# A change to a kernel

A Trainium2 kernel in Tile for eight cores. Each change is traced through the code before it is run; then its result is given, and at the end why.

## The inputs

From the reference program:

~~~python
kernel_name = 'mk_adaln_d1_jaxref_r4_68db62'
~~~

The reference program's inputs, by name, type and shape, before any split over the cores:

~~~text
L0_attn_x: bfloat16 [8, 512, 256]
L0_attn_wq: bfloat16 [256, 256]
L0_attn_wk: bfloat16 [256, 256]
L0_attn_wv: bfloat16 [256, 256]
L0_attn_wgq: bfloat16 [256, 128]
L0_attn_wgk: bfloat16 [256, 128]
L0_attn_wgv: bfloat16 [256, 128]
L0_attn_r_out_w: bfloat16 [128, 256]
L0_attn_gate_local_w: bfloat16 [16, 16]
L0_attn_gate_remote_w: bfloat16 [16, 16]
L0_attn_w_out: bfloat16 [256, 256]
L0_ffn_gate_w: bfloat16 [16, 256]
L0_ffn_w1: bfloat16 [16, 256, 1024]
L0_ffn_w2: bfloat16 [16, 1024, 256]
L0_c: bfloat16 [8, 256]
L0_wmod: bfloat16 [256, 1536]
~~~

## The kernel

This version passes the check below.

~~~python
import numpy as np
import ml_dtypes
from concourse import mybir, bass
from concourse.libnrt import TRN2_NUM_CORES_PER_NODE, PhysicalAddress, get_dma_mask_from_physical, logical_to_physical_core_id
NODE = TRN2_NUM_CORES_PER_NODE
G = [list(range(8))]
BF = mybir.dt.bfloat16
F32 = mybir.dt.float32
I16 = mybir.dt.int16
ALU = mybir.AluOpType
ACTF = mybir.ActivationFunctionType
AX = mybir.AxisListType
CAP = 64
LIMIT = 320.0
NEG = -1.0e9
def input_shard_spec():
    m = ("core_a", "core_b", "hbm")
    return {"L0_attn_x": (m, None, None), "L0_c": (m, None)}
def _consts():
    p = np.arange(128)
    ident = np.eye(128)
    ones = np.ones((128, 128))
    tri = (p[:, None] <= p[None, :]).astype(np.float64)
    j, i = np.arange(128)[:, None], np.arange(64)[None, :]
    base = (j > i) & (j <= i + 64)
    mask1 = np.where(base, 0.0, NEG)
    mask0 = np.where(base & (j >= 64), 0.0, NEG)
    lat, s = (p % 64)[:, None], np.arange(512)[None, :]
    lmask = np.where(lat <= s // 8, 0.0, NEG)
    bm8 = (p[:, None] // 16 == np.arange(8)[None, :]).astype(np.float64)
    gmc = (p[:, None, None] // 16 == (2 * np.arange(4)[None, None, :] + np.arange(2)[None, :, None])).astype(np.float64).reshape(128, 8)
    pool = (p[:, None] // 8 == np.arange(16)[None, :]) * 0.125
    e1024 = np.broadcast_to((1024.0 * np.arange(16))[None, None, :], (128, 4, 16)).reshape(128, 64)
    cb = np.concatenate([ident, mask0, mask1, pool, bm8, gmc, tri, ones, e1024, lmask], axis=1)
    par = (((p[:, None] // 16) % 2) == np.arange(2)[None, :]).astype(np.float64)
    half = ((p[:, None] // 64) == np.arange(2)[None, :]).astype(np.float64)
    e64 = np.broadcast_to((1024.0 * np.arange(16) + 1.0)[None, None, :], (128, 4, 16)).reshape(128, 64)
    sc = 1024.0 * (2 * np.arange(8)[None, :] + p[:, None] // 64) + p[:, None] % 64 + 1.0
    cf = np.concatenate([par, half, e64, sc], axis=1)
    return cb.astype(ml_dtypes.bfloat16), cf.astype(np.float32)
def _iota():
    e2, d, s = np.meshgrid(np.arange(2), np.arange(8), np.arange(64), indexing="ij")
    return (1024 * (2 * d + e2) + s + 1).reshape(1, 1024).astype(np.int16)
def kernel(tc, ins, outs):
    nc = tc.nc
    out = outs[0]
    V, S, P, T = nc.vector, nc.scalar, nc.gpsimd, nc.tensor
    x_d, c_d, wmod_d = ins["L0_attn_x"], ins["L0_c"], ins["L0_wmod"]
    cb_np, cf_np = _consts()
    cb_d = nc.inline_tensor(cb_np, name="cbtab")
    cf_d = nc.inline_tensor(cf_np, name="cftab")
    io_d = nc.inline_tensor(_iota(), name="iotab")
    rk_d = nc.inline_tensor(np.tril(np.ones((8, 8)), -1).astype(np.float32), name="rktab")
    idf_d = nc.inline_tensor(np.concatenate([np.eye(128), np.ones((128, 128))], axis=1).astype(np.float32), name="idftab")
    with (
        tc.sbuf_pool(name="sb", bufs=1) as sb,
        tc.sbuf_pool(name="wk", bufs=3) as wk,
        tc.psum_pool(name="ps", bufs=1) as ps,
        nc.allow_non_contiguous_dma(reason="small column loads"),
    ):
        def psS():
            return ps.tile([128, 512], F32, name="psS", tag="s", bufs=4)
        def psM():
            return ps.tile([128, 512], F32, name="psM", tag="m", bufs=2)
        def psO():
            return ps.tile([128, 512], F32, name="psO", tag="o", bufs=1)
        def psX(shape=(128, 512), dt=F32):
            return ps.tile(list(shape), dt, name="psX", tag="x", bufs=1)
        nhalf = sb.tile([128, 2], F32, name="nhalf")
        V.memset(nhalf[:], -0.5)
        dum = sb.tile([128, 1], F32, name="dum")
        V.memset(dum[:], 0.0)
        wz = sb.tile([128, 512], BF, name="wz")
        V.memset(wz[:], 0.0)
        S.activation(dum[:], dum[:], ACTF.Tanh)
        def warm(n, lhsT, rhs):
            pw = psX()
            for _ in range(n):
                last = T.matmul(pw[:], lhsT=lhsT, rhs=rhs, start=True, stop=True)
            return last
        warm(9, wz[:, 0:128], wz[:])
        x_sb = sb.tile([128, 4, 256], BF, name="x_sb")
        x_v = x_d[0].rearrange("(i p) d -> p i d", p=128)
        nc.sync.dma_start(out=x_sb[:, 0:2], in_=x_v[:, 0:2])
        nc.sync.dma_start(out=x_sb[:, 2:4], in_=x_v[:, 2:4])
        c_col = sb.tile([128, 2], BF, name="c_col")
        nc.scalar.dma_start(out=c_col[:], in_=c_d[0].rearrange("(k p) -> p k", p=128))
        cbt = sb.tile([128, cb_np.shape[1]], BF, name="cbt")
        nc.scalar.dma_start(out=cbt[:, 0:288], in_=cb_d[:, 0:288])
        wmod = sb.tile([128, 2, 1536], BF, name="wmod")
        wmod_v = wmod_d.rearrange("(k p) c -> p k c", p=128)
        nc.sync.dma_start(out=wmod[:, :, 0:512], in_=wmod_v[:, :, 0:512])
        def loadw(name, src, n, eng=nc.sync):
            t = sb.tile([128, 2, n], BF, name=name)
            eng.dma_start(out=t[:], in_=src.rearrange("(k p) c -> p k c", p=128))
            return t
        wq = loadw("wq", ins["L0_attn_wq"], 256)
        wkk = loadw("wkk", ins["L0_attn_wk"], 256)
        cft = sb.tile([128, cf_np.shape[1]], F32, name="cft")
        nc.scalar.dma_start(out=cft[:], in_=cf_d[:, :])
        wv = loadw("wv", ins["L0_attn_wv"], 256)
        wgk = loadw("wgk", ins["L0_attn_wgk"], 128)
        wgq = loadw("wgq", ins["L0_attn_wgq"], 128)
        wgv = loadw("wgv", ins["L0_attn_wgv"], 128)
        gcol = sb.tile([128, 2, 2], BF, name="gcol")
        for gi, gn in enumerate(("L0_attn_gate_local_w", "L0_attn_gate_remote_w")):
            P.dma_start(out=gcol[:, gi, :], in_=ins[gn].rearrange("(a j) d -> (j d) a", a=2))
        P.dma_start(out=cbt[:, 288:], in_=cb_d[:, 288:])
        nc.sync.dma_start(out=wmod[:, :, 512:1536], in_=wmod_v[:, :, 512:1536])
        gw_sb = sb.tile([16, 256], BF, name="gw_sb")
        nc.sync.dma_start(out=gw_sb[:], in_=ins["L0_ffn_gate_w"][:, :])
        wo = sb.tile([128, 2, 256], BF, name="wo")
        for e in range(2):
            nc.sync.dma_start(out=wo[:, e, :], in_=ins["L0_attn_w_out"].rearrange("(g e d) c -> e g d c", e=2, d=16)[e])
        rout = sb.tile([128, 256], BF, name="rout")
        nc.sync.dma_start(out=rout[:], in_=ins["L0_attn_r_out_w"][:, :])
        pid = nc.sync.partition_id()
        iota = sb.tile([128, 1024], I16, name="iota")
        nc.sync.dma_start(out=iota[:], in_=io_d[:, :].to_broadcast([128, 1024]))
        rkm = sb.tile([128, 8], F32, name="rkm")
        nc.sync.dma_start(out=rkm[:], in_=rk_d[bass.ds(pid, 1), :].to_broadcast([128, 8]))
        w1 = sb.tile([128, 2, 2, 1024], BF, name="w1")
        w2 = sb.tile([128, 2, 8, 256], BF, name="w2")
        for e in range(2):
            nc.sync.dma_start(out=w1[:, e], in_=ins["L0_ffn_w1"].rearrange("e (k p) h -> e p k h", p=128)[bass.ds(pid * 2 + e, 1)].rearrange("o p k h -> p (o k) h"))
            nc.sync.dma_start(out=w2[:, e], in_=ins["L0_ffn_w2"].rearrange("e (m p) d -> e p m d", p=128)[bass.ds(pid * 2 + e, 1)].rearrange("o p m d -> p (o m) d"))
        idf = sb.tile([128, 256], F32, name="idf")
        nc.sync.dma_start(out=idf[:], in_=idf_d[:, :])
        o = 0
        def seg(n):
            nonlocal o
            r = cbt[:, o:o + n]
            o += n
            return r
        ident, mask01, poolm, bm8, gmc = seg(128), seg(128), seg(16), seg(8), seg(8)
        tri, onesb, e1024, lmask = seg(128), seg(128), seg(64), seg(512)
        mask1 = mask01[:, 64:128]
        par, half, e1p1, slotcol = cft[:, 0:2], cft[:, 2:4], cft[:, 4:68], cft[:, 68:76]
        hT = sb.tile([128, 2, 576], BF, name="hT")
        V.memset(hT[:, :, 0:64], 0.0)
        KT = sb.tile([128, 2, 576], BF, name="KT")
        V.memset(KT[:, :, 0:64], 0.0)
        Vx = sb.tile([128, 8, 16, 17], BF, name="Vx")
        V.memset(Vx[:, :, :, 16:17], 1.0)
        GVb = sb.tile([128, 4, 2, 17], BF, name="GVb")
        for u in range(2):
            V.memset(GVb[64 * u:64 * u + 64, :, u, 16:17], 1.0)
            V.memset(GVb[64 * u:64 * u + 64, :, 1 - u, 16:17], 0.0)
        def ln_stats(mv, i, src):
            st = wk.tile([128, 6], F32, name="st")
            V.bn_stats(out=st[:], in_=src)
            V.bn_aggr(out=mv[:, i, :], in_=st[:])
        def rstd(mv, rs, lo, hi):
            ve = wk.tile([128, 2], F32, name="ve")
            V.tensor_scalar_add(ve[:, 0:hi - lo], mv[:, lo:hi, 1], 1e-5)
            return P.tensor_tensor(out=rs[:, lo:hi], in0=ve[:, 0:hi - lo], in1=nhalf[:, 0:hi - lo], op=ALU.pow)
        mv1 = sb.tile([128, 4, 2], F32, name="mv1")
        rs1 = sb.tile([128, 4], F32, name="rs1")
        n1 = sb.tile([128, 4, 256], BF, name="n1")
        for u in range(2):
            for i in (2 * u, 2 * u + 1):
                ln_stats(mv1, i, x_sb[:, i, :])
            last_pow = rstd(mv1, rs1, 2 * u, 2 * u + 2)
        for i in range(4):
            lastn = V.tensor_scalar(out=n1[:, i, :], in0=x_sb[:, i, :], scalar1=mv1[:, i, 0:1], scalar2=rs1[:, i:i + 1], op0=ALU.subtract, op1=ALU.mult)
        recvf = [sb.tile([128, 8, 256], BF, name=f"recvf{i}") for i in range(4)]
        with tc.issue_after(last_pow.ins):
            for i in range(4):
                P.memset(recvf[i][:].rearrange("p a b -> p (a b)").bitcast(F32), 0.0)
        sil = sb.tile([128, 2], F32, name="sil")
        S.activation(sil[:], c_col[:], ACTF.Tanh, scale=0.5)
        scol = sb.tile([128, 2], BF, name="scol")
        V.scalar_tensor_tensor(out=sil[:], in0=sil[:], scalar=1.0, in1=c_col[:], op0=ALU.add, op1=ALU.mult)
        V.tensor_scalar_mul(scol[:], sil[:], 0.5)
        modp = psM()
        for idx in range(4):
            for k in range(2):
                lastm = T.matmul(modp[:, idx:idx + 1], lhsT=wmod[:, k, idx * 128:(idx + 1) * 128], rhs=scol[:, k:k + 1], start=(k == 0), stop=(k == 1))
        modc = sb.tile([128, 4], F32, name="modc")
        with tc.issue_after(lastn.ins):
            V.tensor_copy(modc[:, 0:2], modp[:, 0:2])
            V.tensor_scalar_add(modc[:, 2:4], modp[:, 2:4], 1.0)
        with tc.issue_after(lastm.ins):
            warm(3, wz[:, 0:128], wz[:])
        xtp = psX((128, 1024), BF)
        xT = sb.tile([128, 2, 512], BF, name="xT")
        for k in range(2):
            for i in range(4):
                T.transpose(xtp[:, k * 512 + i * 128:k * 512 + (i + 1) * 128], x_sb[:, i, k * 128:(k + 1) * 128], ident)
        S.copy(xT[:].rearrange("p a b -> p (a b)"), xtp[:])
        tps = [ps.tile([128, 512], BF, name="tp", tag="m", bufs=2) for _ in range(2)]
        for i in range(4):
            for c in range(2):
                lastt = T.transpose(tps[c][:, i * 128:(i + 1) * 128], n1[:, i, c * 128:(c + 1) * 128], ident)
        with tc.issue_after(lastt.ins):
            warm(2, wz[:, 0:128], wz[:])
        V.tensor_scalar(out=hT[:, 0, 64:576], in0=tps[0][:], scalar1=modc[:, 2:3], scalar2=modc[:, 0:1], op0=ALU.mult, op1=ALU.add)
        S.activation(hT[:, 1, 64:576], tps[1][:], ACTF.Identity, scale=modc[:, 3:4], bias=modc[:, 1:2])
        QT = sb.tile([128, 2, 512], BF, name="QT")
        Qp = sb.tile([128, 2, 2, 512], BF, name="Qp")
        for a in range(2):
            pq, pk = psS(), psS()
            for k in range(2):
                T.matmul(pq[:], lhsT=wq[:, k, a * 128:(a + 1) * 128], rhs=hT[:, k, 64:576], start=(k == 0), stop=(k == 1))
            S.copy(QT[:, a, :], pq[:])
            for k in range(2):
                T.matmul(pk[:], lhsT=wkk[:, k, a * 128:(a + 1) * 128], rhs=hT[:, k, 64:576], start=(k == 0), stop=(k == 1))
            if a:
                S.copy(KT[:, a, 64:576], pk[:])
            else:
                V.tensor_copy(KT[:, a, 64:576], pk[:])
            for s in range(2):
                V.tensor_scalar(out=Qp[:, a, s, :], in0=QT[:, a, :], scalar1=par[:, s:s + 1], scalar2=None, op0=ALU.mult)
        def vproj(n2):
            pv = psM()
            for h in range(2):
                n = 2 * n2 + h
                for k in range(2):
                    T.matmul(pv[:, h * 256:(h + 1) * 256], lhsT=hT[:, k, n * 64:n * 64 + 128], rhs=wv[:, k, :], start=(k == 0), stop=(k == 1))
            src = pv[:].rearrange("p (n h d) -> p n h d", n=2, d=16)
            dst = Vx[:, 2 * n2:2 * n2 + 2, :, 0:16]
            if n2 % 2 == 0:
                V.tensor_copy(dst, src)
            else:
                S.copy(dst, src)
        pts = {n: [] for n in range(4)}
        def scores(n2, rp):
            sps = [psS(), psS()]
            for u in range(2):
                msk_ap = mask01.rearrange("p (n q) -> p n q", n=2).unsqueeze(2).to_broadcast([128, 2, 4, 64]) if n2 == 0 else mask1.unsqueeze(1).to_broadcast([128, 8, 64])
                T.matmul(sps[u][:], lhsT=ident, rhs=msk_ap, start=True, stop=False)
            for cc in range(4):
                n, a = 2 * n2 + cc // 2, cc % 2
                for u in range(2):
                    r = 2 * rp + u
                    rr = slice(32 * r, 32 * r + 32)
                    T.matmul(sps[u][:, cc * 128:(cc + 1) * 128], lhsT=KT[rr, a, n * 64:n * 64 + 128], rhs=Qp[rr, a, :, n * 64:(n + 1) * 64], start=False, stop=(cc == 3), tile_position=(32 * r, 0))
            for u in range(2):
                pt = wk.tile([128, 2, 2, 2, 64], BF, name="pt", bufs=16)
                S.activation(pt[:].rearrange("p n a s q -> p (n a s q)"), sps[u][:], ACTF.Exp, scale=0.25)
                pts[n2].append(pt)
        def t64(nm, dt=F32):
            return sb.tile([128, 4, 16], dt, name=nm)
        def b16(ap, n=4):
            return ap.unsqueeze(2).to_broadcast([128, n, 16])
        ONb = sb.tile([128, 8, 128], BF, name="ONb")
        lrec = sb.tile([128, 8, 8], F32, name="lrec")
        lgt = sb.tile([128, 8, 8], F32, name="lgt")
        LRT = sb.tile([128, 2, 512], BF, name="LRT")
        x2 = sb.tile([128, 4, 256], F32, name="x2")
        mv2 = sb.tile([128, 4, 2], F32, name="mv2")
        rs2 = sb.tile([128, 4], F32, name="rs2")
        nmr = sb.tile([128, 4], F32, name="nmr")
        n2t = sb.tile([128, 4, 256], BF, name="n2t")
        lg, sl = t64("lg"), t64("sl")
        msk = t64("msk", BF)
        mx = sb.tile([128, 4], F32, name="mx")
        slot = sb.tile([128, 4], F32, name="slot")
        oh = [sb.tile([128, 4, 512], BF, name=f"oh{s}") for s in range(2)]
        def pv_norm(n2):
            po = psO()
            pov = po[:, 0:272].rearrange("p (n j x) -> p n j x", n=2, j=8)
            for r in range(4):
                for u in range(2):
                    for a in range(2):
                        aj = a * 4 + r
                        for s in range(2):
                            T.matmul(pov[s * 64:(s + 1) * 64, u, aj, :], lhsT=pts[n2][r][:, u, a, s, :], rhs=Vx[:, 2 * n2 + u, 2 * aj + s, :], start=True, stop=True)
            sl2 = slice(2 * n2, 2 * n2 + 2)
            V.reciprocal(lrec[:, sl2, :], pov[:, :, :, 16])
            V.tensor_mul(lgt[:, sl2, :], lrec[:, sl2, :], TG[:, 0, sl2, :])
            V.tensor_mul(ONb[:, sl2, :].rearrange("p n (j d) -> p n j d", d=16), pov[:, :, :, 0:16], lgt[:, sl2, :].unsqueeze(3).to_broadcast([128, 2, 8, 16]))
        GwC = sb.tile([128, 2, 2, 2, 4], BF, name="GwC")
        for gi in range(2):
            for a in range(2):
                V.tensor_scalar(out=GwC[:, a, :, gi, :], in0=gmc.rearrange("p (s j) -> p s j", s=2), scalar1=gcol[:, gi, a:a + 1], scalar2=None, op0=ALU.mult)
        php = psO()
        for i in range(4):
            for c in range(2):
                T.matmul(php[:, c * 64 + i * 16:c * 64 + i * 16 + 16], lhsT=n1[:, i, c * 128:(c + 1) * 128], rhs=poolm, start=True, stop=True)
        hp = sb.tile([128, 2, 64], BF, name="hp")
        for c in range(2):
            V.tensor_scalar(out=hp[:, c], in0=php[:, c * 64:c * 64 + 64], scalar1=modc[:, 2 + c:3 + c], scalar2=modc[:, c:c + 1], op0=ALU.mult, op1=ALU.add)
        plcs = {}
        def post_a(i):
            tok = slice(i * 128, (i + 1) * 128)
            tpl = psX() if i in (0, 3) else psS()
            for u in range(2):
                T.matmul(tpl[:, u * 128:(u + 1) * 128], lhsT=ONb[:, 2 * i + u, :], rhs=ident, start=True, stop=False)
                T.matmul(tpl[:, u * 128:(u + 1) * 128], lhsT=RRg[:, 2 * i + u, :], rhs=ident, start=False, stop=True)
            S.copy(LRT[:, :, tok].rearrange("p e (n q) -> p n e q", n=2), tpl[:, 0:256].rearrange("p (n e q) -> p n e q", n=2, e=2))
            px = psX() if i in (0, 3) else psS()
            for e in range(2):
                T.matmul(px[:, 0:256], lhsT=LRT[:, e, tok], rhs=wop[:, e, :], start=(e == 0), stop=False)
            T.matmul(px[:, 0:256], lhsT=ident, rhs=x_sb[:, i, :], start=False, stop=True)
            plc = plcs[i] = psM()
            for k in range(2):
                for hl in range(2):
                    T.matmul(plc[:, 32:48], lhsT=xT[:, k, tok], rhs=gwh[:, k, hl, :], start=(k == 0 and hl == 0), stop=False)
            for e in range(2):
                for hl in range(2):
                    T.matmul(plc[:, 32:48], lhsT=LRT[:, e, tok], rhs=WW[:, e, hl, :], start=False, stop=(e == 1 and hl == 1))
            ln_stats(mv2, i, px[:, 0:256])
            rstd(mv2, rs2, i, i + 1)
            S.copy(x2[:, i, :], px[:, 0:256])
            V.scalar_tensor_tensor(out=nmr[:, i:i + 1], in0=mv2[:, i, 0:1], scalar=-1.0, in1=rs2[:, i:i + 1], op0=ALU.mult, op1=ALU.mult)
            S.activation(n2t[:, i, :], x2[:, i, :], ACTF.Identity, scale=rs2[:, i:i + 1], bias=nmr[:, i:i + 1])
        def post_b(i):
            plc = plcs[i]
            V.scalar_tensor_tensor(out=lg[:, i, :], in0=plc[:, 32:48], scalar=rs2[:, i:i + 1], in1=csb[:], op0=ALU.mult, op1=ALU.add)
            V.reduce_max(out=mx[:, i:i + 1], in_=lg[:, i, :], axis=AX.X)
            V.tensor_scalar(out=msk[:, i, :], in0=lg[:, i, :], scalar1=mx[:, i:i + 1], scalar2=None, op0=ALU.is_ge)
            T.matmul(plc[:, 0:16], lhsT=ident, rhs=e1024[:, 0:16], start=True, stop=False)
            for i2 in range(i):
                T.matmul(plc[:, 0:16], lhsT=onesb, rhs=msk[:, i2, :], start=False, stop=False)
            T.matmul(plc[:, 0:16], lhsT=tri, rhs=msk[:, i, :], start=False, stop=True)
            V.tensor_mul(sl[:, i, :], plc[:, 0:16], msk[:, i, :])
            V.reduce_sum(out=slot[:, i:i + 1], in_=sl[:, i, :], axis=AX.X)
            for s in range(2):
                V.tensor_scalar(out=oh[s][:, i, :], in0=iota[:, s * 512:(s + 1) * 512], scalar1=slot[:, i:i + 1], scalar2=None, op0=ALU.is_equal)
        with tc.manual_schedule(engines={mybir.EngineType.PE}):
            GQT = sb.tile([128, 512], BF, name="GQT")
            pg = psM()
            for k in range(2):
                T.matmul(pg[:], lhsT=wgq[:, k, :], rhs=hT[:, k, 64:576], start=(k == 0), stop=(k == 1))
            S.copy(GQT[:], pg[:])
            pgk = psO()
            for k in range(2):
                T.matmul(pgk[:, 0:64], lhsT=wgk[:, k, :], rhs=hp[:, k, :], start=(k == 0), stop=(k == 1))
            for u in range(2):
                for k in range(2):
                    T.matmul(pgk[64 * u:64 * u + 64, 128:256], lhsT=hp[:, k, :], rhs=wgv[:, k, :], start=(k == 0), stop=(k == 1))
            GKb = sb.tile([128, 2, 64], BF, name="GKb")
            for u in range(2):
                V.tensor_scalar(out=GKb[:, u, :], in0=pgk[:, 0:64], scalar1=par[:, u:u + 1], scalar2=None, op0=ALU.mult)
            for u in range(2):
                V.tensor_scalar(out=GVb[:, :, u, 0:16], in0=pgk[:, 128:256].rearrange("p (q u d) -> p q u d", u=2, d=16)[:, :, u, :], scalar1=half[:, u:u + 1], scalar2=None, op0=ALU.mult)
            vproj(0)
            scores(0, 0)
            scores(0, 1)
            pgt = psX()
            pgt5 = pgt[:, 0:128].rearrange("p (g n a j) -> p g n a j", g=2, n=8, a=2)
            for n in range(8):
                for a in range(2):
                    for s in range(2):
                        T.matmul(pgt5[s * 64:(s + 1) * 64, :, n, a, :], lhsT=QT[:, a, n * 64:(n + 1) * 64], rhs=GwC[:, a, s], start=True, stop=True)
            TG = sb.tile([128, 2, 8, 8], F32, name="TG")
            S.activation(TG[:].rearrange("p g n j -> p (g n j)"), pgt[:, 0:128], ACTF.Tanh, scale=0.5)
            V.tensor_scalar_add(TG[:], TG[:], 1.0)
            modp2 = pgt[:, 128:136]
            for idx in range(6):
                cc0 = (512, 640, 768, 896, 1024, 1152)[idx]
                for k in range(2):
                    T.matmul(modp2[:, idx:idx + 1], lhsT=wmod[:, k, cc0:cc0 + 128], rhs=scol[:, k:k + 1], start=(k == 0), stop=(k == 1))
            modd = sb.tile([128, 6], F32, name="modd")
            V.tensor_copy(modd[:, 0:4], modp2[:, 0:4])
            V.tensor_scalar_add(modd[:, 4:6], modp2[:, 4:6], 1.0)
            sbc, cbc = modd[:, 2:4], modd[:, 4:6]
            scb = sb.tile([128, 2, 128], BF, name="scb")
            V.tensor_copy(scb[:], scol[:].unsqueeze(2).to_broadcast([128, 2, 128]))
            gac = sb.tile([128, 2], F32, name="gac")
            sg2 = sb.tile([128, 2], F32, name="sg2")
            ab2 = sb.tile([128, 2], F32, name="ab2")
            V.scalar_tensor_tensor(out=ab2[:], in0=modd[:, 0:2], scalar=-1.0, in1=modd[:, 0:2], op0=ALU.mult, op1=ALU.max)
            V.tensor_scalar(out=sg2[:], in0=modd[:, 0:2], scalar1=0.0, scalar2=0.5, op0=ALU.is_ge, op1=ALU.subtract)
            V.scalar_tensor_tensor(out=gac[:], in0=ab2[:], scalar=0.25, in1=sg2[:], op0=ALU.max, op1=ALU.mult)
            vproj(1)
            pgg = psX()
            for k in range(2):
                T.matmul(pgg[:, 0:256], lhsT=scb[:, k, :], rhs=wmod[:, k, 512:768], start=(k == 0), stop=(k == 1))
            for k in range(2):
                T.matmul(pgg[:, 256:512], lhsT=scb[:, k, :], rhs=wmod[:, k, 1280:1536], start=(k == 0), stop=(k == 1))
            pgs = sb.tile([128, 512], F32, name="pgs")
            S.copy(pgs[:], pgg[:])
            gg = sb.tile([128, 512], F32, name="gg")
            S.activation(gg[:], pgg[:], ACTF.Abs)
            sgg = sb.tile([128, 512], F32, name="sgg")
            def guard(lo, hi):
                P.tensor_scalar(out=gg[:, lo:hi], in0=gg[:, lo:hi], scalar1=0.25, scalar2=None, op0=ALU.max)
                P.tensor_scalar(out=sgg[:, lo:hi], in0=pgs[:, lo:hi], scalar1=0.0, scalar2=0.5, op0=ALU.is_ge, op1=ALU.subtract)
                P.tensor_mul(gg[:, lo:hi], gg[:, lo:hi], sgg[:, lo:hi])
            wop = sb.tile([128, 2, 256], BF, name="wop")
            guard(0, 256)
            for e in range(2):
                P.tensor_mul(wop[:, e, :], wo[:, e, :], gg[:, 0:256])
            RP = sb.tile([128, 4, 512], BF, name="RP")
            rsp = [psS() for _ in range(4)]
            for q in range(4):
                T.matmul(rsp[q][:], lhsT=ident, rhs=lmask, start=True, stop=False)
            for q in range(4):
                rr = slice(32 * q, 32 * q + 32)
                T.matmul(rsp[q][:], lhsT=GKb[rr].rearrange("p u l -> p (u l)"), rhs=GQT[rr, :], start=False, stop=True, tile_position=(32 * q, 0))
            for q in range(4):
                S.activation(RP[:, q, :], rsp[q][:], ACTF.Exp, scale=0.25)
            gwp = psX((128, 1024), BF)
            for k in range(2):
                T.transpose(gwp[:, k * 16:(k + 1) * 16], gw_sb[:, k * 128:(k + 1) * 128], ident[0:16, 0:16])
            gwf = sb.tile([128, 2, 16], F32, name="gwf")
            gwgf = sb.tile([128, 2, 16], F32, name="gwgf")
            gwr = sb.tile([128, 2, 3, 16], BF, name="gwr")
            gwh = sb.tile([128, 2, 2, 16], BF, name="gwh")
            gwg = sb.tile([128, 2, 2, 16], BF, name="gwg")
            for k in range(2):
                V.tensor_scalar(out=gwf[:, k, :], in0=gwp[:, k * 16:(k + 1) * 16], scalar1=cbc[:, k:k + 1], scalar2=None, op0=ALU.mult)
                V.tensor_scalar(out=gwr[:, k, 2, :], in0=gwp[:, k * 16:(k + 1) * 16], scalar1=sbc[:, k:k + 1], scalar2=None, op0=ALU.mult)
            V.tensor_copy(gwr[:, :, 0, :], gwf[:])
            V.tensor_sub(gwr[:, :, 1, :], gwf[:], gwr[:, :, 0, :])
            woT = sb.tile([128, 2, 2, 128], BF, name="woT")
            for e in range(2):
                for k in range(2):
                    T.transpose(gwp[:, 512 + (e * 2 + k) * 128:512 + (e * 2 + k + 1) * 128], wo[:, e, k * 128:(k + 1) * 128], ident)
            V.tensor_copy(woT[:].rearrange("p e k c -> p (e k c)"), gwp[:, 512:1024])
            scores(1, 0)
            pv_norm(0)
            remt = sb.tile([128, 4, 128], BF, name="remt")
            rrec = sb.tile([128, 4, 8], F32, name="rrec")
            for u in range(2):
                prm = psM()
                for i in range(2):
                    for q in range(4):
                        T.matmul(prm[:, i * 136 + q * 34:i * 136 + q * 34 + 34], lhsT=RP[:, q, (2 * u + i) * 128:(2 * u + i + 1) * 128], rhs=GVb[:, q].rearrange("p h x -> p (h x)"), start=True, stop=True)
                prv = prm[:, 0:272].rearrange("p (i h x) -> p i h x", i=2, h=8)
                V.reciprocal(rrec[:, 2 * u:2 * u + 2, :], prv[:, :, :, 16])
                V.tensor_mul(remt[:, 2 * u:2 * u + 2, :].rearrange("p i (h d) -> p i h d", d=16), prv[:, :, :, 0:16], rrec[:, 2 * u:2 * u + 2, :].unsqueeze(3).to_broadcast([128, 2, 8, 16]))
            scores(1, 1)
            pcs = psX()
            for k in range(2):
                for hl in range(2):
                    T.matmul(pcs[:, 0:16], lhsT=onesb, rhs=gwr[:, k, hl, :], start=(k == 0 and hl == 0), stop=(k == 1 and hl == 1))
            for k in range(2):
                T.matmul(pcs[:, 16:32], lhsT=onesb, rhs=gwr[:, k, 2, :], start=(k == 0), stop=(k == 1))
            csb = sb.tile([128, 16], F32, name="csb")
            V.tensor_copy(csb[:], pcs[:, 16:32])
            V.scalar_tensor_tensor(out=gwf[:], in0=pcs[:, 0:16].unsqueeze(1).to_broadcast([128, 2, 16]), scalar=-1.0 / 256.0, in1=gwf[:], op0=ALU.mult, op1=ALU.add)
            for k in range(2):
                V.tensor_scalar(out=gwgf[:, k, :], in0=gwf[:, k, :], scalar1=gac[:, k:k + 1], scalar2=None, op0=ALU.mult)
            V.tensor_copy(gwh[:, :, 0, :], gwf[:])
            V.tensor_sub(gwh[:, :, 1, :], gwf[:], gwh[:, :, 0, :])
            V.tensor_copy(gwg[:, :, 0, :], gwgf[:])
            V.tensor_sub(gwg[:, :, 1, :], gwgf[:], gwg[:, :, 0, :])
            prt = ps.tile([128, 512], BF, name="prt", tag="m", bufs=2)
            for i in range(4):
                T.transpose(prt[:, i * 128:(i + 1) * 128], remt[:, i, :], ident)
            remL = sb.tile([128, 512], BF, name="remL")
            V.tensor_copy(remL[:], prt[:])
            scores(2, 0)
            vproj(2)
            pv_norm(1)
            routp = sb.tile([128, 2, 128], BF, name="routp")
            P.tensor_copy(routp[:].rearrange("p e (g d) -> p e g d", d=16), rout[:].rearrange("p (g e d) -> p e g d", e=2, d=16))
            RRg = sb.tile([128, 8, 128], BF, name="RRg")
            for u in range(2):
                pr = psM()
                for n4 in range(4):
                    n = 4 * u + n4
                    for s in range(2):
                        T.matmul(pr[s * 64:(s + 1) * 64, n4 * 128:(n4 + 1) * 128], lhsT=remL[:, n * 64:(n + 1) * 64], rhs=routp[:, s, :], start=True, stop=True)
                V.tensor_mul(RRg[:, 4 * u:4 * u + 4].rearrange("p n (j d) -> p n j d", d=16), pr[:].rearrange("p (n j d) -> p n j d", n=4, d=16), TG[:, 1, 4 * u:4 * u + 4, :].unsqueeze(3).to_broadcast([128, 4, 8, 16]))
            pww = pcs[:, 64:128]
            for e in range(2):
                for k in range(2):
                    for hl in range(2):
                        T.matmul(pww[:, e * 16:(e + 1) * 16], lhsT=woT[:, e, k, :], rhs=gwg[:, k, hl, :], start=(k == 0 and hl == 0), stop=(k == 1 and hl == 1))
            WW = sb.tile([128, 2, 2, 16], BF, name="WW")
            pww3 = pww[:, 0:32].rearrange("p (e c) -> p e c", e=2)
            V.tensor_copy(WW[:, :, 0, :], pww3)
            V.tensor_sub(WW[:, :, 1, :], pww3, WW[:, :, 0, :])
            scores(2, 1)
            vproj(3)
            scores(3, 0)
            post_a(0)
            pv_norm(2)
            scores(3, 1)
        post_a(1)
        post_b(0)
        pv_norm(3)
        post_a(2)
        post_b(1)
        post_a(3)
        post_b(2)
        post_b(3)
        pds = [[psS() for c in range(2)] for e in range(2)]
        for i in range(4):
            for e in range(2):
                for c in range(2):
                    lastd = T.matmul(pds[e][c][:], lhsT=n2t[:, i, c * 128:(c + 1) * 128], rhs=oh[e][:, i, :], start=(i == 0), stop=(i == 3))
        recvh = [sb.tile([128, 8, 2, 64], BF, name=f"recvh{e}") for e in range(2)]
        sendh = [sb.tile([128, 8, 2, 64], BF, name=f"sendh{e}") for e in range(2)]
        for e in range(2):
            for c in range(2):
                dst = sendh[e][:, :, c, :]
                src = pds[e][c][:].rearrange("p (r x) -> p r x", r=8)
                if c == 0:
                    lastv = V.tensor_scalar(out=dst, in0=src, scalar1=cbc[:, c:c + 1], scalar2=sbc[:, c:c + 1], op0=ALU.mult, op1=ALU.add)
                else:
                    S.activation(dst, src, ACTF.Identity, scale=cbc[:, c:c + 1], bias=sbc[:, c:c + 1])
        with tc.issue_after(lastd.ins):
            warm(8, wz[:, 0:128], wz[:])
        pct = psX()
        for i in range(4):
            T.matmul(pct[:, 0:16], lhsT=onesb, rhs=msk[:, i, :], start=(i == 0), stop=(i == 3))
        cnt = sb.tile([128, 16], F32, name="cnt")
        S.copy(cnt[:], pct[:, 0:16])
        ex = t64("ex")
        V.tensor_sub(lg[:], lg[:], b16(mx[:]))
        S.activation(ex[:], lg[:], ACTF.Exp)
        cnta = sb.tile([128, 8, 16], F32, name="cnta")
        recvo = sb.tile([128, 8, 256], BF, name="recvo")
        with tc.collective(replica_groups=G, shared_outs=[recvh[0][:], recvh[1][:], cnta[:], recvo[:]] + [t[:] for t in recvf], sems=9) as cc:
            sem = cc.sems
            incs = []
            for e in range(2):
                incs.append(cc.remote_dma_broadcast_einops(recvh[e][:].rearrange("p r c x -> p r (c x)"), sendh[e][:].rearrange("p r c x -> p r (c x)"), remote_sem=sem[1 + e], rearrange="R p S f -> S p R f"))
            inc_c = cc.remote_dma_broadcast_einops(cnta[:], cnt[:], remote_sem=sem[0], repeat="R p f -> S p R f")
            for e in range(2):
                cc.wait_inc(sem[1 + e], incs[e], acquire=[recvh[e][:]])
            cc.wait_inc(sem[0], inc_c, acquire=[cnta[:]])
            guard(256, 512)
            gbh = gg[:, 256:512]
            hid = [sb.tile([128, 8, 512], BF, name=f"hid{e}") for e in range(2)]
            sendo = sb.tile([128, 8, 256], BF, name="sendo")
            inco = []
            for e in range(2):
                for m in range(8):
                    ph = psS()
                    for k in range(2):
                        T.matmul(ph[:], lhsT=w1[:, e, k, m * 128:(m + 1) * 128], rhs=recvh[e][:, :, k, :], start=(k == 0), stop=(k == 1))
                    if m % 2 and e == 1:
                        V.tensor_scalar_max(hid[e][:, m, :], ph[:], 0.0)
                    else:
                        S.activation(hid[e][:, m, :], ph[:], ACTF.Relu)
                for t in range(4):
                    pe = psM()
                    for m in range(8):
                        T.matmul(pe[:, 0:256], lhsT=hid[e][:, m, t * 128:(t + 1) * 128], rhs=w2[:, e, m, :], start=(m == 0), stop=(m == 7))
                    S.copy(sendo[e * 64:(e + 1) * 64, 2 * t, :], pe[0:64, 0:256])
                    V.tensor_copy(sendo[e * 64:(e + 1) * 64, 2 * t + 1, :], pe[64:128, 0:256])
                inco.append(cc.remote_dma_broadcast_einops(recvo[e * 64:(e + 1) * 64], sendo[e * 64:(e + 1) * 64], remote_sem=sem[3 + e], rearrange="R p S f -> S p R f"))
                if e == 0:
                    with tc.issue_after(lastv.ins):
                        diag = sb.tile([128, 4, 128], F32, name="diag")
                        for i in range(4):
                            V.tensor_scalar(out=diag[:, i, :], in0=idf[:, 0:128], scalar1=slot[:, i:i + 1], scalar2=None, op0=ALU.mult)
                        psr = psX()
                        T.matmul(psr[:], lhsT=idf[:, 128:256], rhs=diag[:].rearrange("p i t -> p (i t)"), start=True, stop=True)
                        sr = sb.tile([128, 512], I16, name="sr")
                        V.tensor_copy(sr[:], psr[:])
                        cT = sb.tile([128, 8, 512], BF, name="cT")
                        for kt in range(8):
                            V.tensor_scalar(out=cT[:, kt, :], in0=sr[:], scalar1=slotcol[:, kt:kt + 1], scalar2=None, op0=ALU.is_equal)
                        prob = sb.tile([128, 4], F32, name="prob")
                        V.reduce_sum(out=prob[:], in_=ex[:], axis=AX.X)
                        V.reciprocal(prob[:], prob[:])
                        offm = sb.tile([128, 8, 16], F32, name="offm")
                        V.tensor_mul(offm[:], cnta[:], rkm[:].unsqueeze(2).to_broadcast([128, 8, 16]))
                        offs = sb.tile([128, 16], F32, name="offs")
                        V.reduce_sum(out=offs[:], in_=offm[:].rearrange("p r e -> p e r"), axis=AX.X)
                        V.tensor_sub(offs[:], offs[:], e1p1[:, 0:16])
                        kp = t64("kp")
                        V.tensor_mul(kp[:], msk[:], offs[:].unsqueeze(1).to_broadcast([128, 4, 16]))
                        keep = sb.tile([128, 4], F32, name="keep")
                        V.reduce_sum(out=keep[:], in_=kp[:], axis=AX.X)
                        V.tensor_add(keep[:], keep[:], slot[:])
                        V.tensor_scalar(out=keep[:], in0=keep[:], scalar1=LIMIT, scalar2=2.0, op0=ALU.is_lt, op1=ALU.mult)
                        wgt = sb.tile([128, 4], F32, name="wgt")
                        V.tensor_mul(wgt[:], keep[:], prob[:])
            for e in range(2):
                cc.wait_inc(sem[3 + e], inco[e], acquire=[recvo[e * 64:(e + 1) * 64]])
            fin = [sb.tile([128, 256], BF, name=f"fin{i}") for i in range(4)]
            for i in range(4):
                py = psS()
                for kt in range(8):
                    T.matmul(py[:, 0:256], lhsT=cT[:, kt, i * 128:(i + 1) * 128], rhs=recvo[:, kt, :], start=(kt == 0), stop=(kt == 7))
                tmp = wk.tile([128, 256], F32, name="tmp")
                V.scalar_tensor_tensor(out=tmp[:], in0=py[:, 0:256], scalar=wgt[:, i:i + 1], in1=gbh, op0=ALU.mult, op1=ALU.mult)
                V.tensor_add(fin[i][:], tmp[:], x2[:, i, :])
            for i in range(4):
                for arm in tc.SwitchCoreId([mybir.EngineType.Pool], n=256):
                    me = arm.logical % 8
                    base = arm.logical - me
                    phys = logical_to_physical_core_id(base, arm.node_id_4, trn_type="TRN2")
                    pa = PhysicalAddress.from_phys(phys)
                    mask = get_dma_mask_from_physical(int(arm) % NODE, phys)
                    cc.remote_dma(recvf[i][:, me, :], fin[i][:], remote_sem=sem[5 + i], pid=pa.pnc, routing_id=pa.rid, dma_engine_mask=mask)
                    if me == 0:
                        cc.wait_inc(sem[5 + i], 96, acquire=[recvf[i][:]])
        ov = out.rearrange("r (i p) d -> i p r d", p=128)
        for i in range(4):
            (nc.sync if i % 2 == 0 else nc.scalar).dma_start(out=ov[i], in_=recvf[i][:])
~~~

## The check

Each version is built for the chip and then run in the instruction-level simulator with its race detector on. The run must end, and the outputs must be finite and agree with the reference within bounds. A version can fail by a data race, a semaphore race, a deadlock, NaN or inf, wrong values, a read of memory that it has not written, or a refusal by the build. The simulator fills memory that was never written with NaN and refuses most reads of bytes that still belong to an earlier tile. Tile gives a tile its slot at its first write; tiles of one tag take their slots in the order in which the code first writes them, while other ready work may be reordered; a deadlock over slots is found when the kernel is built.

## Change 1, to the kernel above

~~~diff
--- before.py
+++ after.py
@@ -282,13 +282,15 @@
         for c in range(2):
             V.tensor_scalar(out=hp[:, c], in0=php[:, c * 64:c * 64 + 64], scalar1=modc[:, 2 + c:3 + c], scalar2=modc[:, c:c + 1], op0=ALU.mult, op1=ALU.add)
         plcs = {}
-        def post_a(i):
+        def post_a1(i):
             tok = slice(i * 128, (i + 1) * 128)
             tpl = psX() if i in (0, 3) else psS()
             for u in range(2):
                 T.matmul(tpl[:, u * 128:(u + 1) * 128], lhsT=ONb[:, 2 * i + u, :], rhs=ident, start=True, stop=False)
                 T.matmul(tpl[:, u * 128:(u + 1) * 128], lhsT=RRg[:, 2 * i + u, :], rhs=ident, start=False, stop=True)
             S.copy(LRT[:, :, tok].rearrange("p e (n q) -> p n e q", n=2), tpl[:, 0:256].rearrange("p (n e q) -> p n e q", n=2, e=2))
+        def post_a2(i):
+            tok = slice(i * 128, (i + 1) * 128)
             px = psX() if i in (0, 3) else psS()
             for e in range(2):
                 T.matmul(px[:, 0:256], lhsT=LRT[:, e, tok], rhs=wop[:, e, :], start=(e == 0), stop=False)
@@ -335,10 +337,12 @@
                 V.tensor_scalar(out=GKb[:, u, :], in0=pgk[:, 0:64], scalar1=par[:, u:u + 1], scalar2=None, op0=ALU.mult)
             for u in range(2):
                 V.tensor_scalar(out=GVb[:, :, u, 0:16], in0=pgk[:, 128:256].rearrange("p (q u d) -> p q u d", u=2, d=16)[:, :, u, :], scalar1=half[:, u:u + 1], scalar2=None, op0=ALU.mult)
-            vproj(0)
-            scores(0, 0)
-            scores(0, 1)
             pgt = psX()
+            modp2 = pgt[:, 128:136]
+            for idx in range(6):
+                cc0 = (512, 640, 768, 896, 1024, 1152)[idx]
+                for k in range(2):
+                    T.matmul(modp2[:, idx:idx + 1], lhsT=wmod[:, k, cc0:cc0 + 128], rhs=scol[:, k:k + 1], start=(k == 0), stop=(k == 1))
             pgt5 = pgt[:, 0:128].rearrange("p (g n a j) -> p g n a j", g=2, n=8, a=2)
             for n in range(8):
                 for a in range(2):
@@ -347,11 +351,6 @@
             TG = sb.tile([128, 2, 8, 8], F32, name="TG")
             S.activation(TG[:].rearrange("p g n j -> p (g n j)"), pgt[:, 0:128], ACTF.Tanh, scale=0.5)
             V.tensor_scalar_add(TG[:], TG[:], 1.0)
-            modp2 = pgt[:, 128:136]
-            for idx in range(6):
-                cc0 = (512, 640, 768, 896, 1024, 1152)[idx]
-                for k in range(2):
-                    T.matmul(modp2[:, idx:idx + 1], lhsT=wmod[:, k, cc0:cc0 + 128], rhs=scol[:, k:k + 1], start=(k == 0), stop=(k == 1))
             modd = sb.tile([128, 6], F32, name="modd")
             V.tensor_copy(modd[:, 0:4], modp2[:, 0:4])
             V.tensor_scalar_add(modd[:, 4:6], modp2[:, 4:6], 1.0)
@@ -364,7 +363,65 @@
             V.scalar_tensor_tensor(out=ab2[:], in0=modd[:, 0:2], scalar=-1.0, in1=modd[:, 0:2], op0=ALU.mult, op1=ALU.max)
             V.tensor_scalar(out=sg2[:], in0=modd[:, 0:2], scalar1=0.0, scalar2=0.5, op0=ALU.is_ge, op1=ALU.subtract)
             V.scalar_tensor_tensor(out=gac[:], in0=ab2[:], scalar=0.25, in1=sg2[:], op0=ALU.max, op1=ALU.mult)
+            vproj(0)
+            scores(0, 0)
+            scores(0, 1)
+            gwp = psX((128, 1024), BF)
+            for k in range(2):
+                T.transpose(gwp[:, k * 16:(k + 1) * 16], gw_sb[:, k * 128:(k + 1) * 128], ident[0:16, 0:16])
+            woT = sb.tile([128, 2, 2, 128], BF, name="woT")
+            for e in range(2):
+                for k in range(2):
+                    T.transpose(gwp[:, 512 + (e * 2 + k) * 128:512 + (e * 2 + k + 1) * 128], wo[:, e, k * 128:(k + 1) * 128], ident)
+            gwf = sb.tile([128, 2, 16], F32, name="gwf")
+            gwgf = sb.tile([128, 2, 16], F32, name="gwgf")
+            gwr = sb.tile([128, 2, 3, 16], BF, name="gwr")
+            gwh = sb.tile([128, 2, 2, 16], BF, name="gwh")
+            gwg = sb.tile([128, 2, 2, 16], BF, name="gwg")
+            for k in range(2):
+                V.tensor_scalar(out=gwf[:, k, :], in0=gwp[:, k * 16:(k + 1) * 16], scalar1=cbc[:, k:k + 1], scalar2=None, op0=ALU.mult)
+                V.tensor_scalar(out=gwr[:, k, 2, :], in0=gwp[:, k * 16:(k + 1) * 16], scalar1=sbc[:, k:k + 1], scalar2=None, op0=ALU.mult)
+            V.tensor_copy(gwr[:, :, 0, :], gwf[:])
+            V.tensor_sub(gwr[:, :, 1, :], gwf[:], gwr[:, :, 0, :])
+            V.tensor_copy(woT[:].rearrange("p e k c -> p (e k c)"), gwp[:, 512:1024])
+            RP = sb.tile([128, 4, 512], BF, name="RP")
+            rsp = [psS() for _ in range(4)]
+            for q in range(4):
+                T.matmul(rsp[q][:], lhsT=ident, rhs=lmask, start=True, stop=False)
+            for q in range(4):
+                rr = slice(32 * q, 32 * q + 32)
+                T.matmul(rsp[q][:], lhsT=GKb[rr].rearrange("p u l -> p (u l)"), rhs=GQT[rr, :], start=False, stop=True, tile_position=(32 * q, 0))
+            for q in range(4):
+                S.activation(RP[:, q, :], rsp[q][:], ACTF.Exp, scale=0.25)
+            pv_norm(0)
+            scores(1, 0)
             vproj(1)
+            pcs = psX()
+            for k in range(2):
+                for hl in range(2):
+                    T.matmul(pcs[:, 0:16], lhsT=onesb, rhs=gwr[:, k, hl, :], start=(k == 0 and hl == 0), stop=(k == 1 and hl == 1))
+            for k in range(2):
+                T.matmul(pcs[:, 16:32], lhsT=onesb, rhs=gwr[:, k, 2, :], start=(k == 0), stop=(k == 1))
+            csb = sb.tile([128, 16], F32, name="csb")
+            V.tensor_copy(csb[:], pcs[:, 16:32])
+            V.scalar_tensor_tensor(out=gwf[:], in0=pcs[:, 0:16].unsqueeze(1).to_broadcast([128, 2, 16]), scalar=-1.0 / 256.0, in1=gwf[:], op0=ALU.mult, op1=ALU.add)
+            for k in range(2):
+                V.tensor_scalar(out=gwgf[:, k, :], in0=gwf[:, k, :], scalar1=gac[:, k:k + 1], scalar2=None, op0=ALU.mult)
+            V.tensor_copy(gwh[:, :, 0, :], gwf[:])
+            V.tensor_sub(gwh[:, :, 1, :], gwf[:], gwh[:, :, 0, :])
+            V.tensor_copy(gwg[:, :, 0, :], gwgf[:])
+            V.tensor_sub(gwg[:, :, 1, :], gwgf[:], gwg[:, :, 0, :])
+            scores(1, 1)
+            remt = sb.tile([128, 4, 128], BF, name="remt")
+            rrec = sb.tile([128, 4, 8], F32, name="rrec")
+            for u in range(2):
+                prm = psM()
+                for i in range(2):
+                    for q in range(4):
+                        T.matmul(prm[:, i * 136 + q * 34:i * 136 + q * 34 + 34], lhsT=RP[:, q, (2 * u + i) * 128:(2 * u + i + 1) * 128], rhs=GVb[:, q].rearrange("p h x -> p (h x)"), start=True, stop=True)
+                prv = prm[:, 0:272].rearrange("p (i h x) -> p i h x", i=2, h=8)
+                V.reciprocal(rrec[:, 2 * u:2 * u + 2, :], prv[:, :, :, 16])
+                V.tensor_mul(remt[:, 2 * u:2 * u + 2, :].rearrange("p i (h d) -> p i h d", d=16), prv[:, :, :, 0:16], rrec[:, 2 * u:2 * u + 2, :].unsqueeze(3).to_broadcast([128, 2, 8, 16]))
             pgg = psX()
             for k in range(2):
                 T.matmul(pgg[:, 0:256], lhsT=scb[:, k, :], rhs=wmod[:, k, 512:768], start=(k == 0), stop=(k == 1))
@@ -383,69 +440,15 @@
             guard(0, 256)
             for e in range(2):
                 P.tensor_mul(wop[:, e, :], wo[:, e, :], gg[:, 0:256])
-            RP = sb.tile([128, 4, 512], BF, name="RP")
-            rsp = [psS() for _ in range(4)]
-            for q in range(4):
-                T.matmul(rsp[q][:], lhsT=ident, rhs=lmask, start=True, stop=False)
-            for q in range(4):
-                rr = slice(32 * q, 32 * q + 32)
-                T.matmul(rsp[q][:], lhsT=GKb[rr].rearrange("p u l -> p (u l)"), rhs=GQT[rr, :], start=False, stop=True, tile_position=(32 * q, 0))
-            for q in range(4):
-                S.activation(RP[:, q, :], rsp[q][:], ACTF.Exp, scale=0.25)
-            gwp = psX((128, 1024), BF)
-            for k in range(2):
-                T.transpose(gwp[:, k * 16:(k + 1) * 16], gw_sb[:, k * 128:(k + 1) * 128], ident[0:16, 0:16])
-            gwf = sb.tile([128, 2, 16], F32, name="gwf")
-            gwgf = sb.tile([128, 2, 16], F32, name="gwgf")
-            gwr = sb.tile([128, 2, 3, 16], BF, name="gwr")
-            gwh = sb.tile([128, 2, 2, 16], BF, name="gwh")
-            gwg = sb.tile([128, 2, 2, 16], BF, name="gwg")
-            for k in range(2):
-                V.tensor_scalar(out=gwf[:, k, :], in0=gwp[:, k * 16:(k + 1) * 16], scalar1=cbc[:, k:k + 1], scalar2=None, op0=ALU.mult)
-                V.tensor_scalar(out=gwr[:, k, 2, :], in0=gwp[:, k * 16:(k + 1) * 16], scalar1=sbc[:, k:k + 1], scalar2=None, op0=ALU.mult)
-            V.tensor_copy(gwr[:, :, 0, :], gwf[:])
-            V.tensor_sub(gwr[:, :, 1, :], gwf[:], gwr[:, :, 0, :])
-            woT = sb.tile([128, 2, 2, 128], BF, name="woT")
-            for e in range(2):
-                for k in range(2):
-                    T.transpose(gwp[:, 512 + (e * 2 + k) * 128:512 + (e * 2 + k + 1) * 128], wo[:, e, k * 128:(k + 1) * 128], ident)
-            V.tensor_copy(woT[:].rearrange("p e k c -> p (e k c)"), gwp[:, 512:1024])
-            scores(1, 0)
-            pv_norm(0)
-            remt = sb.tile([128, 4, 128], BF, name="remt")
-            rrec = sb.tile([128, 4, 8], F32, name="rrec")
-            for u in range(2):
-                prm = psM()
-                for i in range(2):
-                    for q in range(4):
-                        T.matmul(prm[:, i * 136 + q * 34:i * 136 + q * 34 + 34], lhsT=RP[:, q, (2 * u + i) * 128:(2 * u + i + 1) * 128], rhs=GVb[:, q].rearrange("p h x -> p (h x)"), start=True, stop=True)
-                prv = prm[:, 0:272].rearrange("p (i h x) -> p i h x", i=2, h=8)
-                V.reciprocal(rrec[:, 2 * u:2 * u + 2, :], prv[:, :, :, 16])
-                V.tensor_mul(remt[:, 2 * u:2 * u + 2, :].rearrange("p i (h d) -> p i h d", d=16), prv[:, :, :, 0:16], rrec[:, 2 * u:2 * u + 2, :].unsqueeze(3).to_broadcast([128, 2, 8, 16]))
-            scores(1, 1)
-            pcs = psX()
-            for k in range(2):
-                for hl in range(2):
-                    T.matmul(pcs[:, 0:16], lhsT=onesb, rhs=gwr[:, k, hl, :], start=(k == 0 and hl == 0), stop=(k == 1 and hl == 1))
-            for k in range(2):
-                T.matmul(pcs[:, 16:32], lhsT=onesb, rhs=gwr[:, k, 2, :], start=(k == 0), stop=(k == 1))
-            csb = sb.tile([128, 16], F32, name="csb")
-            V.tensor_copy(csb[:], pcs[:, 16:32])
-            V.scalar_tensor_tensor(out=gwf[:], in0=pcs[:, 0:16].unsqueeze(1).to_broadcast([128, 2, 16]), scalar=-1.0 / 256.0, in1=gwf[:], op0=ALU.mult, op1=ALU.add)
-            for k in range(2):
-                V.tensor_scalar(out=gwgf[:, k, :], in0=gwf[:, k, :], scalar1=gac[:, k:k + 1], scalar2=None, op0=ALU.mult)
-            V.tensor_copy(gwh[:, :, 0, :], gwf[:])
-            V.tensor_sub(gwh[:, :, 1, :], gwf[:], gwh[:, :, 0, :])
-            V.tensor_copy(gwg[:, :, 0, :], gwgf[:])
-            V.tensor_sub(gwg[:, :, 1, :], gwgf[:], gwg[:, :, 0, :])
+            scores(2, 0)
             prt = ps.tile([128, 512], BF, name="prt", tag="m", bufs=2)
             for i in range(4):
                 T.transpose(prt[:, i * 128:(i + 1) * 128], remt[:, i, :], ident)
             remL = sb.tile([128, 512], BF, name="remL")
             V.tensor_copy(remL[:], prt[:])
-            scores(2, 0)
             vproj(2)
             pv_norm(1)
+            scores(2, 1)
             routp = sb.tile([128, 2, 128], BF, name="routp")
             P.tensor_copy(routp[:].rearrange("p e (g d) -> p e g d", d=16), rout[:].rearrange("p (g e d) -> p e g d", e=2, d=16))
             RRg = sb.tile([128, 8, 128], BF, name="RRg")
@@ -456,7 +459,8 @@
                     for s in range(2):
                         T.matmul(pr[s * 64:(s + 1) * 64, n4 * 128:(n4 + 1) * 128], lhsT=remL[:, n * 64:(n + 1) * 64], rhs=routp[:, s, :], start=True, stop=True)
                 V.tensor_mul(RRg[:, 4 * u:4 * u + 4].rearrange("p n (j d) -> p n j d", d=16), pr[:].rearrange("p (n j d) -> p n j d", n=4, d=16), TG[:, 1, 4 * u:4 * u + 4, :].unsqueeze(3).to_broadcast([128, 4, 8, 16]))
-            pww = pcs[:, 64:128]
+            pwt = psX()
+            pww = pwt[:, 0:64]
             for e in range(2):
                 for k in range(2):
                     for hl in range(2):
@@ -465,18 +469,21 @@
             pww3 = pww[:, 0:32].rearrange("p (e c) -> p e c", e=2)
             V.tensor_copy(WW[:, :, 0, :], pww3)
             V.tensor_sub(WW[:, :, 1, :], pww3, WW[:, :, 0, :])
-            scores(2, 1)
             vproj(3)
             scores(3, 0)
-            post_a(0)
+            post_a1(0)
             pv_norm(2)
             scores(3, 1)
-        post_a(1)
+            post_a2(0)
+            post_a1(1)
+        post_a2(1)
         post_b(0)
         pv_norm(3)
-        post_a(2)
+        post_a1(2)
+        post_a2(2)
         post_b(1)
-        post_a(3)
+        post_a1(3)
+        post_a2(3)
         post_b(2)
         post_b(3)
         pds = [[psS() for c in range(2)] for e in range(2)]
~~~

### Trace

1. Hunks in order.
 - `post_a(i)` splits into `post_a1` (tag `x` or `s`, writes `LRT`) and `post_a2` (`px`, `plc` in tag `m`, statistics, `n2t`).
 - `vproj(0)` and `scores(0, *)` move down. The six `modp2` column groups move ahead of the `pgt5` matmuls, in the same bank of `pgt`.
 - After `gac` come `vproj(0)`, `scores(0, *)`, `gwp` (tag `x`), `RP`/`rsp` (four `s`), `pv_norm(0)`, `scores(1, 0)`, `vproj(1)`, `pcs` (tag `x`), `scores(1, 1)`, `remt`/`prm` (tag `m`), then `pgg` (tag `x`).
 - The old copies of those blocks go. `scores(2, 0)` comes before `prt`, and `scores(2, 1)` before `routp`.
 - `pww` leaves `pcs` for a new tile `pwt = psX()`, columns 0:64.
 - The tail calls `post_a1(0)`, `pv_norm(2)`, `scores(3, 1)`, `post_a2(0)`, `post_a1(1)` inside the manual PE block, and the rest outside.

2. Does the bank of `pgt` survive the swap? `modp2` is fp32 columns 128:136. Group idx=0 runs k=0 with `start=True` and k=1 with `start=False`, with nothing of another group between. The middle group idx=3 and the last, idx=5, do the same. Each later `start=True` clears written bits over the bank and quadrants, but the Trainium skill's page "PSUM — Partial Sum Buffer" says the data stays. The 32 `pgt5` matmuls are all `start=True, stop=True`, write columns 0:128 only, and accumulate nothing. `modp2[:, 0:4]` and `[4:6]` therefore still hold complete sums when `modd` is copied. Columns 134:136 are not read.

3. Inputs of the moved `modp2` and `pgt5`: `wmod[:, k, 512:1280]` comes from the sync DMA of `wmod[:, :, 512:1536]`, issued before, and no input of that DMA depends on PE. `scol`, `QT` and `GwC` are all written above the block. PE may stall on the DMA, but there is no cycle.

4. The readers of `pgt` are ACT (`Tanh` on 0:128) and DVE (`modd`). Could they collide in one bank? Two engines on one bank of one tensor are serialised by the dependency tracker, so this closes on the reads of the same tile `pgt`.

5. Tag `x`, one slot, first writes in order: `pgt`, `gwp`, `pcs`, `pgg`, `pwt`, `tpl0`, `px0`, then `tpl3`, `px3`, `psr` and others later. For each the last reader must be able to run before the next first write.
 - `pgt`: `TG` and `modd`, both needing only earlier PE work.
 - `gwp`: the `gwf`, `gwr[:, k, 2]` and `woT` copies, which need `cbc`, `sbc` from `modd`.
 - `pcs`: `csb` and the `gwf` update. The old late use `pcs[:, 64:128]` is gone, so nothing holds `pcs` past `pgg`.
 - `pgg`: `S.copy(pgs)` and `Abs`.
 - `pwt`: the two `WW` operations.
 - `tpl0`: `S.copy(LRT…)`, in `post_a1(0)`, before `px0`.
 No reader waits for a later PE instruction, so no slot cycle arises in this tag.

6. `gwp` now takes all six transposes before any DVE read. The first two write BF columns 0:32, and the other four write 512:1024. All runs are even and word aligned, so no half-word spills over. The first `V.tensor_scalar` reads 0:16 and 16:32, still intact. The two gate transposes have K=16 and the following four K=128, with no DVE wait between them now. Is that a row-tile conflict? Both small ones start at partition 0, and the big ones use the full array. The stated collision concerns different row tiles of one tiling mode. `scores` already puts an `ident` matmul of K=128 and then K=32 tiles into one bank, though in the opposite order. The skill does not say what happens across tiling modes. This stays a small remainder.

7. Tag `s`, four slots. `scores(0,0)` takes two and `scores(0,1)` two. `rsp[0..3]` then take all four, each after the `Exp` of its predecessor. The `Exp` writes `pt`, whose `bufs=16` equals 8 calls × 2, so no `pt` waits on a release. `rsp` is freed by `S.activation(RP…)`, then `scores(1,0)` takes two. At the end `scores(3,1)` takes two, and `post_a1(1)` takes one, read by a single `S.copy`. `px1` takes another outside. No cycle.

8. Tag `m`, two slots: `pg`, `vproj(0)`, `vproj(1)`, `prm` twice, `prt`, `vproj(2)`, `pr` twice, `vproj(3)`, `plc0`, `plc1`. Only `plc` tiles are long-lived. `plc0` is held to `post_b(0)`, and `plc1` is taken in `post_a2(1)` before it: two slots. `plc2` comes after `post_b(0)`, and `plc3` after `post_b(1)`. `post_a1` takes nothing of tag `m`. The order fits exactly.

9. Tag `o`: `php`, `pgk`, then `po` four times. `pgk` is read by `GKb` and `GVb`, before `pv_norm(0)`. Each `po` is read by the DVE operations of its own `pv_norm`.

10. Is every score ready before its `pv_norm`?
 - `pv_norm(0)`: `pts[0]` has 2+2 entries in order r=0..3, `Vx[0:2]` from `vproj(0)`, `TG` above.
 - `pv_norm(1)`: `scores(1,0)`, `vproj(1)`, `scores(1,1)` all precede it.
 - `pv_norm(2)`: `scores(2,0)`, `vproj(2)`, `scores(2,1)` precede it.
 - `pv_norm(3)`: `scores(3,1)` and `vproj(3)` precede it.

11. Other moved reads. `rsp` uses `GKb`, `GQT`, `lmask`: written. `prm` uses `RP` and `GVb`: written, with the ones columns set by the memsets. `pcs` uses `gwr` parts 0, 1, 2, all written after `gwp`. `gwgf` uses `gac`, computed before `vproj(0)`. `pgg` uses `scb`, also before. `remL` reads `prt` after `remt` is written for both u. `pww` uses `woT` and `gwg`, and `pww3` is 0:32 of `pwt`, exactly the columns written by e=0 and e=1. `tensor_sub` there has one PSUM input only.

12. The split functions. `post_a1(0)` reads `ONb[:, 0:2]` and `RRg`, both written. `post_a2(0)` reads `LRT`, `wop`, `gwh`, `WW`, `xT`, all written, and redefines `tok`. `post_a1(1)` writes `LRT` columns 128:256, disjoint from those `post_a2(0)` reads, and needs `ONb[:, 2:4]` from `pv_norm(1)`. Every `i` has one `post_a1` before its `post_a2`, and `post_b(i)` after. `guard` is defined in the moved `pgg` block before both calls. Later names `cbc`, `sbc`, `csb` exist. SBUF tile set is unchanged.

13. Weighing: no step found a fault. The riskiest new access is the `pgt` bank, where `modp2` sums wait under 32 later `start=True` matmuls. It is closed by `start=(k == 0), stop=(k == 1)` running as complete groups first, since a start clears bits and not data. The only remainder is the K=16 to K=128 adjacency in `gwp`. The forecast is a pass.

Verdict before the run: it passes the check (chance of passing: 92 in 100).

### Result

The version passed the check.

## Why change 1 passed

A near version deadlocked:

~~~text
concourse.bass_interp.DeadlockException: Deadlock detected!
Tile psX_582 (needed by I-583, InstMatmult from kernel.py::427) is waiting for a slot of tag 'x' of pool 'ps' (bufs=1); all of that tag's slots are held by psX_526.
If the tiles on a line above must be live at the same time, raise bufs= for their tag or give some of them another tag.
Core 0, ins I-584, InstMatmult from kernel.py::427 deadlocked waiting for instruction I-583, InstMatmult from kernel.py::427 to start in instruction I-584
Core 0, ins I-585, InstMatmult from kernel.py::429 deadlocked waiting for instruction I-584, InstMatmult from kernel.py::427 to start in instruction I-585
[cut]
~~~

From that version to this one:

~~~diff
--- before.py
+++ after.py
@@ -460,5 +460,6 @@
                         T.matmul(pr[s * 64:(s + 1) * 64, n4 * 128:(n4 + 1) * 128], lhsT=remL[:, n * 64:(n + 1) * 64], rhs=routp[:, s, :], start=True, stop=True)
                 V.tensor_mul(RRg[:, 4 * u:4 * u + 4].rearrange("p n (j d) -> p n j d", d=16), pr[:].rearrange("p (n j d) -> p n j d", n=4, d=16), TG[:, 1, 4 * u:4 * u + 4, :].unsqueeze(3).to_broadcast([128, 4, 8, 16]))
-            pww = pcs[:, 64:128]
+            pwt = psX()
+            pww = pwt[:, 0:64]
             for e in range(2):
                 for k in range(2):
~~~

Tag `x` has `bufs=1`, and the change moves `pcs = psX()` ahead of `pgg = psX()`. In the kernel before the change `pgg` came first, and the next `x` tile after `pcs` was the `tpl` of `post_a(0)`, written after `WW`. That order let `pww = pcs[:, 64:128]` reuse `pcs` late.

In the new order, that late view would keep `pcs` live past `pgg`. Its slot is released only after the `WW` reads, and those need the `pww` matmuls. Under `tc.manual_schedule(engines={mybir.EngineType.PE})` those matmuls stand behind the `pgg` matmuls on PE. The `pgg` matmuls wait for the slot: a cycle.

The near version shows it. The header `+363,65` of change 1's diff puts line 427 at the first `pgg` matmul, and the near version has the same lines up to there, so psX_582 is `pgg`. I-583 and I-584 are its two `k` trips, and I-585 on line 429 is the second loop. The message does not name the variable of psX_526. With one slot and first writes in code order, the holder is the `x` tile written just before `pgg`, which is `pcs`, and the only lines that differ from the passing version remove its late view.

`pwt = psX()` with `pww = pwt[:, 0:64]` breaks the cycle. The last readers of `pcs` become the `csb` copy and the `gwf` update, which need no later PE work. `pwt` is first written after `pgg` and read by the two `WW` operations before `tpl` of `post_a1(0)`. The rule comes from the message and the stated slot behaviour: one slot, released only after every access of its tile.

The trace in hindsight. The forecast was right. Step 5 decided it: "The old late use `pcs[:, 64:128]` is gone, so nothing holds `pcs` past `pgg`" names the exact risk and what closes it. Step 13 ranked the `pgt` bank as riskier, though the near version broke at `pcs`. The pass settles the slot orders of steps 5, 7, 8 and 9, since a deadlock over slots is found when the kernel is built, and for the simulator the `pgt` column order of step 2. The K=16 to K=128 adjacency of step 6 is settled there only; on a chip it is not run. No step rested on left-out lines.

To carry over. When a tile of a one-slot tag is moved ahead of another tile of that tag in a hand-ordered PE block, find every late view of the moved tile. Any matmul into such a view that stands behind the other tile's first write closes a slot cycle.
